# A change to a kernel

A Trainium2 kernel in raw Bass for eight cores. Each change is traced through the code before it is run; then its result is given, and at the end why.

## The inputs

The reference program's inputs, by name, type and shape, before any split over the cores:

~~~text
L0_attn_x: float32 [8, 2048, 1024]
L0_attn_Wq: float32 [1024, 1024]
L0_attn_Wk: float32 [1024, 1024]
L0_attn_Wv: float32 [1024, 1024]
L0_attn_Wo: float32 [1024, 1024]
L0_ffn_ln_gamma: float32 [1024]
L0_ffn_ln_beta: float32 [1024]
L0_ffn_fc1_q: int32 [1024, 4096]
L0_ffn_fc1_scales: float32 [8, 4096]
L0_ffn_fc1_bias: float32 [4096]
L0_ffn_fc2_q: int32 [4096, 1024]
L0_ffn_fc2_scales: float32 [32, 1024]
L0_ffn_fc2_bias: float32 [1024]
~~~

## The kernel

This version passes the check below. Parts that the changes do not touch are left out, as marked.

~~~python
import numpy as np
from contextlib import ExitStack
import concourse.bass as bass
import concourse.mybir as mybir
from concourse.bass_utils import run_bass_kernel_spmd
F32 = mybir.dt.float32
BF16 = mybir.dt.bfloat16
I32 = mybir.dt.int32
AF = mybir.ActivationFunctionType
ALU = mybir.AluOpType
P = 128
T = 2048
D = 1024
FF = 4096
TB = 512
NTB = 4
NP = 8
NU = 32
NSUB = 16
EPS_LN = 1e-5
EPS_PHI = 1e-6
EPS_DEN = 1e-6
CLIP = 32.0
V_O = 0
QB_O = 4160
KB_O = 5184
AM_O = 6208
KN_O = 7232
ST_O = 7744
TQ_O = 8264
TK_O = 8776
OS_O = 9288
PO_O = [10312, 12104]
PD_O = [13896, 16384]
WQ_O = 0
WK_O = 2048
WV_O = 4096
SG_O = 6144
WO_O = 8192
NM_O = 18432
RT_O = [8192, 12288]
PO2_O = [8192, 9984]
PD2_O = [12288, 14336]
RW_N = 19456
XD_O = [0, 4096]
XR_O = 16384
SE_O = 14336
W1_O = [0, 3584]
YO_O = [7168, 9216]
YT_O = 11264
U1_O = 13312
W2_O = [8192, 10240]
ZA_O = 12288
ZB_O = 15360
FX_O = 14336
XB_O = 15872
PR = [(0, 0), (1, 1), (4, 4), (3, 3), (5, 5), (6, 2), (2, 6)]
YQ = [(0, 0), (1, 1), (0, 1), (1, 0)]
PLAST = [None, 0, 1, 4, 3, 5, 6]
CHUNKS = [("q", 0, 0), ("k", 0, 0), ("v", 0, 0), ("v", 0, 1)]
# ... lines 61 to 65 left out
CI = {c: i for i, c in enumerate(CHUNKS)}
NCH = len(CHUNKS)
def cast_slots():
    out = {u: [] for u in range(NU)}
    for p in range(1, NP):
        s = 4 * (p - 1) + (1 if p == 1 else 0)
        out[s] += [CI["q", p, 0], CI["k", p, 0]]
        if p % 2 == 0:
            out[s + 1] += [CI["v", p // 2, 0], CI["v", p // 2, 1]]
    for j in range(8):
        out[26 + j // 2].append(CI["o", j, 0])
    return out
SPLIT = cast_slots()
NPAIR = 2 * NSUB
def prep_at(k):
    if k % 2 == 0 or k == 1:
        return 0
    return 1 if k < 28 else 2
def po_at(k):
    return 1 if k % 2 == 1 and 3 <= k < 26 else 0
def same_place(at, k):
    return max([j for j in range(k) if at(j) == at(k)], default=None)
NST = 2 * NSUB
def fin_step(g):
    return [2 * (g - 18), 2 * (g - 18) + 1] if 18 <= g < 26 else []
def z_tile(k):
    return k % 8, 1 - k // 8
def z_after(r):
    n = [0, 1, 1, 1, 2, 1, 1, 1, 2, 1, 1, 1, 2, 1]
    return range(sum(n[:r]), sum(n[:r + 1]))
def build_nc():
    nc = bass.Bass("TRN2", target_bir_lowering=False)
    def dram(nm, shape, dt=F32, kind="ExternalInput"):
        return nc.dram_tensor(nm, shape, dt, kind=kind).ap()
# ... lines 100 to 115 left out
    o_sc = dram("o_sc", [NP, NTB, P, 1024], BF16, kind="Internal")
    w1_sc = dram("w1_sc", [2 * NSUB, P, 3584], BF16, kind="Internal")
    w2_sc = dram("w2_sc", [2 * NSUB, P, 2048], BF16, kind="Internal")
    s_sc = dram("s_sc", [8, NTB, P, TB], kind="Internal")
    r_sc = dram("r_sc", [2, 4, P, 2048], kind="Internal")
    h_sc = dram("h_sc", [4, P, 7168], BF16, kind="Internal")
    es = ExitStack()
    sbuf = lambda nm, shape, dt=F32: es.enter_context(nc.sbuf_tensor(nm, shape, dt))
    sem = lambda nm: es.enter_context(nc.semaphore(nm))
    with es:
        RX = sbuf("RX", [P, 16384])
        RH = sbuf("RH", [P, 16384])
        RW = sbuf("RW", [P, RW_N])
# ... lines 129 to 134 left out
        BN = sbuf("BN", [P, 12])
        MV = sbuf("MV", [P, 32])
        AV = sbuf("AV", [P, 32])
        NW = sbuf("NW", [P, 32])
        SR = sbuf("SR", [P, 48])
        LT = sbuf("LT", [P, 32])
        DN = sbuf("DN", [P, 16])
        PS = es.enter_context(nc.psum_tensor("PS", [P, 4096], F32))
        XB = RX[:].bitcast(BF16)
        HB = RH[:].bitcast(BF16)
        WB = RW[:].bitcast(BF16)
        HI = RH[:].bitcast(I32)
        WI = RW[:].bitcast(I32)
        def rh(o, n):
            return RH[:, o:o + n]
        def rw(o, n):
            return RW[:, o:o + n]
        def rx(o, n):
            return RX[:, o:o + n]
        def bank(b, o=0, n=512):
            return PS[:, 512 * b + o:512 * b + o + n]
        def hi_t(R, tb, kt, o=0, n=512):
            a = tb * 8192 + kt * 1024 + o
            return R[:, a:a + n]
        def lo_t(R, tb, kt, o=0, n=512):
            a = tb * 8192 + kt * 1024 + 512 + o
            return R[:, a:a + n]
        def split_at(ci):
            kind, i, c = CHUNKS[ci]
            if kind == "q":
                h = 2 * (WQ_O + 1024 * (i % 2))
            elif kind == "k":
                h = 2 * (WK_O + 1024 * (i % 2))
            elif kind == "o":
                h = 2 * (WO_O + 1024 * i)
            else:
                h = 2 * WV_O + 1024 * c
                return h, h + 2048
            return h, h + 1024
        def pd(k, kind, o, n):
            at = prep_at(k)
            if at == 2:
                if kind == 0:
                    return rw(WV_O + o, n)
                return rw(WQ_O + o, n) if o < 1024 else rw(WK_O + o - 1024, n)
            if at == 1:
                return rw(PD2_O[kind] + o, n)
            return rw(PD_O[1] + o, n) if kind else rh(PD_O[0] + o, n)
        def pint(k, kind):
            at = prep_at(k)
            if at == 0 and kind == 0:
                return HI[:, PD_O[0]:PD_O[0] + 1024]
            o = [PD_O, PD2_O, [WV_O, WQ_O]][at][kind]
            return WI[:, o:o + 1024]
        def po(k, kind, o, n):
            if po_at(k):
                a = 2 * PO2_O[kind] + o
                return WB[:, a:a + n]
            a = 2 * PO_O[kind] + o
            return HB[:, a:a + n]
        def rt(b, tt):
            return rw(RT_O[b % 2] + 1024 * tt, 1024)
        def zt(H, nt, blk):
            t = 8 * (1 - blk) + nt
            if H == 0:
                return rx(512 * t, 512)
            return rx(ZA_O + 512 * t, 512) if t < 8 else rw(ZB_O + 512 * (t - 8), 512)
        def fx(e, o):
            if e < 8:
                return rx(1024 * e + o, 512)
            if e < 11:
                return rw(W1_O[0] + 1024 * (e - 8) + o, 512)
            return rh(1024 * (e - 11) + o, 512)
        def ybank(g, m):
            return (7 * g + m) % 3
        def st(j):
            return ST_O + 65 * (j % 8)
        def v_at(b, tt):
            return V_O + (4 * b + tt) * 260
# ... lines 214 to 227 left out
        pdq = [sem("pdq%d" % i) for i in range(2)]
        psm = sem("psm")
        phi = [sem("phi%d" % i) for i in range(2)]
        plo = [sem("plo%d" % i) for i in range(2)]
        pst = [[sem("pst%d%d" % (i, j)) for j in range(2)] for i in range(2)]
        qd = sem("qd")
        kd = sem("kd")
        vd = sem("vd")
        ad = sem("ad")
        ktd = sem("ktd")
        bd = sem("bd")
        cd = sem("cd")
        dd = sem("dd")
        qmn = sem("qmn")
        qln = sem("qln")
        qev = sem("qev")
        kmn = sem("kmn")
        kln = sem("kln")
        kev = sem("kev")
        vev = sem("vev")
        kne = sem("kne")
        aev = sem("aev")
        sev = sem("sev")
        nev = sem("nev")
        ohi = sem("ohi")
        olo = sem("olo")
        ost = [sem("ost%d" % i) for i in range(2)]
        orl = [sem("orl%d" % i) for i in range(NTB)]
        wod = sem("wod")
        wev = sem("wev")
        sst = [sem("sst%d" % i) for i in range(2)]
        hrl = sem("hrl")
        hxl = [sem("hxl%d" % i) for i in range(2)]
        hsb = sem("hsb")
        hxr = sem("hxr")
        hxh = sem("hxh")
        h2x = sem("h2x")
        h2s = sem("h2s")
        hmu = sem("hmu")
        htm = sem("htm")
        hhi = sem("hhi")
        hlo = sem("hlo")
        hos = sem("hos")
        hrd = [sem("hrd%d" % i) for i in range(7)]
        w1l = [sem("w1l%d" % i) for i in range(2)]
        w2l = [sem("w2l%d" % i) for i in range(2)]
        ypd = sem("ypd")
        ycp = sem("ycp")
        yad = sem("yad")
        ysl = sem("ysl")
        yhi = sem("yhi")
        yop = sem("yop")
        zd = sem("zd")
        zev = sem("zev")
        zxl = sem("zxl")
        zxa = sem("zxa")
        fpl = sem("fpl")
        fpg = sem("fpg")
        fpo = sem("fpo")
        fps = sem("fps")
        fxl = [sem("fxl%d" % i) for i in range(16)]
# ... lines 289 to 293 left out
        LDC = 16 * 6
        block = es.enter_context(nc.Block())
        @block.sync
        def _(sync):
            def load_x_rows(b):
                for tt in range(4):
                    if b >= 2:
                        sync.wait_ge(thd, 8 * (b - 1))
                    r = 4 * b + tt
                    sync.dma_start(out=rt(b, tt), in_=x_in[r * P:(r + 1) * P, :]
                                   ).then_inc(xnl[r], 16)
            def load_chunk(ci):
                kind, i, c = CHUNKS[ci]
                if ci >= 2:
                    sync.wait_ge(wlo, ci - 1)
                src = {"q": wq, "k": wk, "v": wv, "o": wo}[kind]
                sync.dma_start(out=rw(SG_O + 1024 * (ci % 2), 1024),
                               in_=src[i][:, 1024 * c:1024 * c + 1024]
                               ).then_inc(wsl[ci % 2], 16)
# ... lines 313 to 328 left out
            def keep_prep(k):
                for kind in range(2):
                    sync.wait_ge(plo[kind], k + 1)
                    dst, n = [(w1_sc, 3584), (w2_sc, 2048)][kind]
                    sync.dma_start(out=dst[k], in_=po(k, kind, 0, n)
                                   ).then_inc(pst[kind][k % 2], 16)
# ... lines 335 to 349 left out
            for u in range(NU):
# ... lines 351 to 361 left out
                if u < 28:
                    sync.wait_ge(olo, u + 1)
                    sync.dma_start(out=o_sc[p, b],
                                   in_=HB[:, 2 * OS_O + 1024 * (u % 2):
                                          2 * OS_O + 1024 * (u % 2) + 1024]
                                   ).then_inc(ost[u % 2], 16)
                if p == 7:
                    sync.wait_ge(kd, 28 + b + 1)
                    sync.wait_ge(ost[b % 2], 16 * ((24 + b) // 2 + 1))
                    sync.dma_start(
                        out=XB[:, b * 8192:b * 8192 + 7 * 1024]
                        .rearrange("r (p w) -> r p w", p=7),
                        in_=o_sc[0:7, b].rearrange("p r w -> r p w")
                    ).then_inc(orl[b], 16)
            keep_prep(NPAIR - 1)
            def load_h(n):
                H, k = divmod(n, 4)
                if k == 0:
                    if H == 0:
                        for kind in range(2):
                            sync.wait_ge(plo[kind], NPAIR)
                        sync.wait_ge(dd, NU)
                        sync.wait_ge(st2, 48)
                    else:
                        sync.wait_ge(hmu, 4)
                    for j in range(3):
                        sync.dma_start(
                            out=rw(XR_O + 1024 * j, 1024),
                            in_=st_sc[j:j + 1, 1024 * H:1024 * H + 1024]
                            .partition_broadcast(P)).then_inc(hrl, 16)
                if n == 0:
                    sync.wait_ge(kd, NU)
                elif n == 1:
                    sync.wait_ge(vd, 64)
                    sync.wait_ge(wlo, NCH)
                else:
                    sync.wait_ge(hlo, n - 1)
                d = XD_O[n % 2]
                src = xt.rearrange("(j k r) t -> k r j t", j=2, k=4)[k]
                t = 1024 * H
                sync.dma_start(out=rw(d + 512, 1024).rearrange("r (j t) -> r j t", j=2),
                               in_=src[:, :, t:t + 512]).then_inc(hxl[n % 2], 16)
                sync.dma_start(out=rw(d, 3072).rearrange("r (j w) -> r j w", j=2)[:, :, 0:512],
                               in_=src[:, :, t + 512:t + 1024]).then_inc(hxl[n % 2], 16)
            def keep_2x(n):
                H, k = divmod(n, 4)
                sync.wait_ge(h2x, n + 1)
                sync.dma_start(out=r_sc[H, k], in_=rw(XD_O[n % 2] + 2048, 2048)
                               ).then_inc(h2s, 16)
            def load_w1(g):
                o = 2 * W1_O[g % 2]
                i = 2 * (g % NSUB)
                sync.dma_start(out=WB[:, o:o + 7168].rearrange("r (c w) -> r c w", c=2),
                               in_=w1_sc[i:i + 2].rearrange("c r w -> r c w")
                               ).then_inc(w1l[g % 2], 16)
            load_h(0)
            load_h(1)
            keep_2x(0)
            for n in range(8):
                if n + 1 < 8:
                    keep_2x(n + 1)
                if n >= 4:
                    sync.wait_ge(hlo, n + 1)
                    sync.dma_start(out=h_sc[n - 4], in_=XB[:, 0:7168]).then_inc(hos, 16)
                if n + 2 < 8:
                    load_h(n + 2)
                if n >= 6:
                    for j in range(2):
                        sync.wait_ge(pst[0][j], 16 * (NPAIR // 2))
                    load_w1(n - 6)
            def load_w2(g):
                o = 2 * W2_O[g % 2]
                i = 2 * (g % NSUB)
                sync.dma_start(out=XB[:, o:o + 4096].rearrange("r (c w) -> r c w", c=2),
                               in_=w2_sc[i:i + 2].rearrange("c r w -> r c w")
                               ).then_inc(w2l[g % 2], 16)
            def load_2x(H, k):
                nt, blk = z_tile(k)
                if 16 * H + k >= 1:
                    sync.wait_ge(zxa, 16 * H + k)
                o = 512 * (2 * blk + nt // 4)
                sync.dma_start(out=rh(XB_O, 512), in_=r_sc[H, nt % 4][:, o:o + 512]
                               ).then_inc(zxl, 16)
            def load_fp(f):
                nt, blk = z_tile(f)
                if f >= 1:
                    sync.wait_ge(fps, 16 * f)
                sync.dma_start(out=rh(FX_O, 512), in_=xt[nt * P:nt * P + P, TB * blk:TB * blk + TB]
                               ).then_inc(fpl, 16)
                sync.dma_start(out=rh(FX_O + 512, 512), in_=s_sc[nt, blk]).then_inc(fpl, 16)
            def keep_fp(f):
                nt, blk = z_tile(f)
                sync.wait_ge(fpo, f + 1)
                sync.dma_start(out=outt[nt * P:nt * P + P, TB * blk:TB * blk + TB],
                               in_=rh(FX_O, 512)).then_inc(fps, 16)
            def load_last(e):
                nt, blk = z_tile(e)
                sync.dma_start(out=fx(e, 0),
                               in_=xt[nt * P:nt * P + P, 1024 + TB * blk:1024 + TB * blk + TB]
                               ).then_inc(fxl[e], 16)
                sync.dma_start(out=fx(e, 512), in_=s_sc[nt, 2 + blk]).then_inc(fxl[e], 16)
            for j in range(2):
                sync.wait_ge(pst[1][j], 16 * (NPAIR // 2))
            sync.wait_ge(h2s, 16 * 8)
            sync.wait_ge(wod, 32)
            load_w2(0)
            load_w2(1)
            for g in range(NST):
                H, i = divmod(g, NSUB)
                if 4 <= i < 12:
                    load_2x(H, 2 * (i - 4))
                    load_2x(H, 2 * (i - 4) + 1)
                if g == NSUB:
                    for j in range(2):
                        sync.wait_ge(sst[j], 16 * 16)
                for f in fin_step(g):
                    load_fp(f)
                    keep_fp(f)
                if g == NSUB - 1:
                    sync.wait_ge(hos, 16 * 4)
                    for m in range(7):
                        sync.wait_ge(ypd, 7 * g + m + 1)
                        o = 512 * PR[m][1]
                        for lo in range(2):
                            sync.dma_start(
                                out=HB[:, 0:4 * 7168].rearrange("r (k w) -> r k w", k=4)[
                                    :, :, o + 3584 * lo:o + 3584 * lo + 512],
                                in_=h_sc[:, :, o + 3584 * lo:o + 3584 * lo + 512]
                                .rearrange("k r w -> r k w")).then_inc(hrd[m], 16)
                if 1 <= g < NST - 1:
                    sync.wait_ge(zd, 16 * g)
                    load_w2(g + 1)
                if g + 2 < NST:
                    sync.wait_ge(ypd, 7 * (g + 1))
                    load_w1(g + 2)
                if g == NST - 3:
                    sync.wait_ge(fps, 16 * 16)
                    for e in range(8):
                        load_last(e)
                if g == NST - 2:
                    sync.wait_ge(ypd, 7 * (g + 1))
                    for e in range(8, 11):
                        load_last(e)
            sync.wait_ge(ypd, 7 * NST)
            for e in range(11, 16):
                load_last(e)
            for e in range(16):
                nt, blk = z_tile(e)
                if e in (13, 15):
                    sync.wait_ge(oed, e // 2 - 5)
                else:
                    sync.wait_ge(oev, 14 if e == 14 else e + 1)
                sync.dma_start(out=outt[nt * P:nt * P + P, 1024 + TB * blk:1024 + TB * blk + TB],
                               in_=zt(1, nt, blk)).then_inc(fst, 16)
# ... lines 516 to 518 left out
        def _(gpsimd):
            def split_lo(ci):
                h, l = split_at(ci)
                gpsimd.wait_ge(whi, ci + 1)
                gpsimd.tensor_tensor(WB[:, l:l + 1024], rw(SG_O + 1024 * (ci % 2), 1024),
                                     WB[:, h:h + 1024], ALU.subtract).then_inc(wlo, 1)
            def p_sums(k):
                a = lambda o: pd(k, 0, o, 256)
                gpsimd.wait_ge(pdq[0], k + 1)
                gpsimd.tensor_tensor(a(1024), a(0), a(768), ALU.add)
                gpsimd.tensor_tensor(a(1536), a(256), a(0), ALU.subtract)
                gpsimd.drain()
                gpsimd.tensor_tensor(a(1280), a(1024), a(256), ALU.subtract)
                gpsimd.drain()
                gpsimd.tensor_tensor(a(1792), a(512), a(1280), ALU.subtract).then_inc(psm, 1)
            def p_lo(k):
                for kind in range(2):
                    gpsimd.wait_ge(phi[kind], k + 1)
                    o, n = [(256, 1792), (0, 1024)][kind]
                    gpsimd.tensor_tensor(po(k, kind, n, n), pd(k, kind, o, n), po(k, kind, 0, n),
                                         ALU.subtract).then_inc(plo[kind], 1)
            def h_sub(n):
                d = XD_O[n % 2]
                gpsimd.wait_ge(hxl[n % 2], 32 * (n // 2 + 1))
                gpsimd.wait_ge(hrl, 48 * (n // 4 + 1))
                a = rw(d + 512, 1024).rearrange("r (j t) -> r j t", j=2)
                b = rw(d, 3072).rearrange("r (j w) -> r j w", j=2)[:, :, 0:512]
                for j, t in ((0, a), (1, b)):
                    m = rw(XR_O + 512 * j, 512).unsqueeze(1).broadcast_to([P, 2, TB])
                    gpsimd.tensor_tensor(t, t, m, ALU.subtract).then_inc(hsb, 1)
            def h_op(n, lo):
                R, o = (HB, 7168 * n) if n < 4 else (XB, 0)
                return R[:, o + 3584 * lo:o + 3584 * lo + 3584]
            def h_lo(n):
                gpsimd.wait_ge(hhi, n + 1)
                gpsimd.tensor_tensor(h_op(n, 1)[:, 1536:3584], rw(XD_O[n % 2] + 2048, 2048),
                                     h_op(n, 0)[:, 1536:3584], ALU.subtract).then_inc(hlo, 1)
            for ci in range(4):
                split_lo(ci)
            for u in range(NU):
                if u >= 1:
                    p_lo(u - 1)
                for ci in SPLIT[u]:
                    split_lo(ci)
                p_sums(u)
                if u == 3:
                    gpsimd.wait_ge(rst, 4)
                    with nc.allow_non_contiguous_dma(reason="token statistics to rows"):
                        for k in range(3):
                            gpsimd.dma_start(
                                out=st_sc[k].rearrange("(i r) -> r i", r=P),
                                in_=SR[:, 16 * k:16 * k + 16]).then_inc(st2, 16)
            p_lo(NU - 1)
            h_sub(0)
            h_sub(1)
            for n in range(8):
                h_lo(n)
                if n + 2 < 8:
                    h_sub(n + 2)
            def y_lo(g, q):
                i, blk = YQ[q]
                y = 2 * YO_O[g % 2] + 1024 * (2 * i + blk)
                gpsimd.wait_ge(yhi, 4 * g + q + 1)
                gpsimd.tensor_tensor(WB[:, y + 512:y + 1024], rw(YT_O + 512 * q, 512),
                                     WB[:, y:y + 512], ALU.subtract).then_inc(yop, 1)
            for g in range(NST):
                y_lo(g, 0)
                for f in fin_step(g):
# ... lines 587 to 589 left out
                    gpsimd.wait_ge(fpl, 32 * (f + 1))
                    gpsimd.tensor_tensor(z, z, rh(FX_O + 512, 512), ALU.mult)
                    gpsimd.drain()
                    gpsimd.tensor_tensor(rh(FX_O, 512), rh(FX_O, 512), z, ALU.add
                                         ).then_inc(fpo, 1)
                for q in range(1, 4):
# ... lines 596 to 602 left out
        def _(vector):
            def newton(y, a, t, out):
                vector.tensor_tensor(t, y, y, ALU.mult)
                vector.drain()
                vector.tensor_tensor(t, t, a, ALU.mult)
                vector.drain()
                vector.tensor_scalar(t, t, -0.5, 1.5, ALU.mult, ALU.add)
                vector.drain()
                vector.tensor_tensor(out, t, y, ALU.mult)
                vector.drain()
            def row_sums(b, tt):
                i = 4 * b + tt
                vector.wait_ge(xnl[i], 16)
                xn = rt(b, tt)
                vector.bn_stats(BN[:, 0:6], xn[:, 0:512])
                vector.bn_stats(BN[:, 6:12], xn[:, 512:1024])
                vector.drain()
                vector.bn_aggr(MV[:, 2 * i:2 * i + 2], BN[:])
                vector.drain()
            def row_vars(b):
                mv = MV[:, 8 * b:8 * b + 8].rearrange("r (i k) -> r i k", k=2)
                a = AV[:, 8 * b:8 * b + 8]
                vector.tensor_scalar_add(a[:, 0:4].unsqueeze(2), mv[:, :, 1:2], EPS_LN)
                vector.drain()
                vector.scalar_tensor_tensor(a[:, 4:8].unsqueeze(2), a[:, 0:4].unsqueeze(2),
                                            EPS_LN, mv[:, :, 1:2], ALU.mult, ALU.add)
                vector.tensor_copy(SR[:, 4 * b:4 * b + 4].unsqueeze(2), mv[:, :, 0:1])
                vector.drain()
                vector.engine_nop().then_inc(lst, 1)
# ... lines 632 to 645 left out
            def row_stats(b):
                for tt in range(4):
                    row_sums(b, tt)
                row_vars(b)
                row_norm(b)
            def x_lo(b):
                for kt in range(8):
                    vector.wait_ge(xhi, 8 * b + kt + 1)
                    vector.tensor_tensor(lo_t(XB, b, kt), bank(6 + kt % 2), hi_t(XB, b, kt),
                                         ALU.subtract).then_inc(xlo, 1)
            def p_dequant(k, kind):
                vector.wait_ge(pql[kind][k % 2], 32 * (k // 2 + 1))
                vector.scalar_tensor_tensor(pd(k, kind, 0, 1024), pint(k, kind), -128.0,
                                            pd(k, kind, 1024, 1024), ALU.add, ALU.mult
                                            ).then_inc(pdq[kind], 1)
            def min_q(u):
                vector.wait_ge(qd, u + 1)
                vector.tensor_scalar_min(rh(TQ_O, 512), bank(0), CLIP).then_inc(qmn, 1)
            def max_q(u):
                vector.wait_ge(qln, u + 1)
                if u >= 2:
                    vector.wait_ge(cd, 2 * (u - 2) + 2)
                vector.scalar_tensor_tensor(
                    rh(QB_O + 512 * (u % 2), 512), rh(TQ_O, 512), EPS_PHI, bank(0),
                    ALU.add, ALU.max).then_inc(qev, 1)
            def min_k(u):
                vector.wait_ge(kd, u + 1)
                vector.tensor_scalar_min(rh(TK_O, 512), bank(1), CLIP).then_inc(kmn, 1)
            def max_k(u):
                vector.wait_ge(kln, u + 1)
                if u >= 2:
                    vector.wait_ge(ktd, u - 1)
                vector.scalar_tensor_tensor(
                    rh(KB_O + 512 * (u % 2), 512), rh(TK_O, 512), EPS_PHI, bank(1),
                    ALU.add, ALU.max).then_inc(kev, 1)
            def masks(u):
                if u >= 1:
                    vector.wait_ge(cd, 2 * u)
                for i in range(2):
                    vector.wait_ge(ad, 2 * u + i + 1)
                    vector.tensor_tensor(rh(AM_O + 512 * i, 512), bank(3 + i), mask[:],
                                         ALU.mult).then_inc(aev, 1)
            def states(u):
                b = u % 4
                for c in range(4):
# ... lines 691 to 696 left out
                    for h in range(2):
# ... lines 698 to 700 left out
                        if j == 1:
                            vector.tensor_copy(new, src)
                        else:
                            vector.tensor_tensor(new, RH[r0:r1, st(j - 1):st(j - 1) + 65],
                                                 src, ALU.add)
# ... lines 706 to 728 left out
            def o_parts(u):
                p, b = divmod(u, 4)
                if p == 7:
                    return hi_t(XB, b, 7), lo_t(XB, b, 7)
                o = 2 * OS_O + 1024 * (u % 2)
                return HB[:, o:o + 512], HB[:, o + 512:o + 1024]
            def o_lo(u):
                h, l = o_parts(u)
                vector.wait_ge(ohi, u + 1)
                vector.tensor_tensor(l, bank(5), h, ALU.subtract).then_inc(olo, 1)
            def h_unit(n):
                k = n % 4
                d = XD_O[n % 2]
                a = rw(d + 512, 1024).rearrange("r (j t) -> r j t", j=2)
                b = rw(d, 3072).rearrange("r (j w) -> r j w", j=2)[:, :, 0:512]
                for j, t in ((0, a), (1, b)):
                    vector.wait_ge(hsb, 2 * n + j + 1)
                    m = rw(XR_O + 1024 + 512 * j, 512).unsqueeze(1).broadcast_to([P, 2, TB])
                    inst = vector.scalar_tensor_tensor(
                        rw(d + 2048 + 1024 * j, 1024).rearrange("r (j t) -> r j t", j=2),
                        t, 2.0, m, ALU.mult, ALU.mult)
                    if j == 1:
                        inst.then_inc(h2x, 1)
                vector.drain()
                for j, t in ((0, a), (1, b)):
                    m = rw(XR_O + 2048 + 512 * j, 512).unsqueeze(1).broadcast_to([P, 2, TB])
                    inst = vector.tensor_tensor(t, t, m, ALU.mult)
                    if j == 1:
                        inst.then_inc(hmu, 1)
                vector.drain()
                for j in range(2):
                    kt = k + 4 * j
                    h = rw(d + 1024 * j, 1024)
                    inst = vector.tensor_scalar(h, h, gs[:, kt:kt + 1], bs[:, kt:kt + 1],
                                                ALU.mult, ALU.add)
                inst.then_inc(hxr, 1)
                R, o = (HB, 7168 * n) if n < 4 else (XB, 0)
                vector.wait_ge(hxh, n + 1)
                vector.tensor_tensor(R[:, o + 3584:o + 5120], rw(d + 512, 1536), R[:, o:o + 1536],
                                     ALU.subtract)
                vector.wait_ge(h2s, 16 * (n + 1))
                vector.tensor_tensor(rw(d + 2048, 512), rw(d, 512), rw(d + 512, 512),
                                     ALU.subtract)
                vector.tensor_tensor(rw(d + 3072, 512), rw(d + 1536, 512), rw(d, 512),
                                     ALU.subtract)
                vector.drain()
                vector.tensor_tensor(rw(d + 2560, 512), rw(d + 1536, 512), rw(d + 2048, 512),
                                     ALU.subtract)
                vector.drain()
                vector.tensor_tensor(rw(d + 3584, 512), rw(d + 1024, 512), rw(d + 2560, 512),
                                     ALU.subtract).then_inc(htm, 1)
            vector.memset(rh(V_O, 4160).rearrange("r (g e) -> r g e", e=65)[:, :, 64:65], 1.0)
            row_stats(0)
            x_lo(0)
            row_stats(1)
            vector.wait_ge(ldc, LDC)
            min_q(0)
            max_q(0)
            min_k(0)
            max_k(0)
            x_lo(1)
            row_stats(2)
            for u in range(NU):
                nu = u + 1
                masks(u)
                if nu < NU:
                    min_q(nu)
# ... lines 796 to 818 left out
            def z_add(s, k):
                H = s // NSUB
# ... lines 821 to 824 left out
                vector.wait_ge(zd, zi + 1)
                if s % NSUB == 0:
                    if zi == 0:
                        vector.wait_ge(hos, 16 * 4)
                    vector.tensor_scalar(z, src, 1.0, b2s[:, nt:nt + 1], ALU.mult, ALU.add
                                         ).then_inc(zev, 1)
                else:
                    vector.wait_ge(zev, zi - 15)
                    vector.tensor_tensor(z, src, z, ALU.add).then_inc(zev, 1)
            def y_sum(g, a):
                m = [1, 2, 3, 4, 3, 5, 6][a]
                q = {0: 0, 4: 1, 5: 2, 6: 3}
                with_ = [0, 0, 1, 1, 2, 3, 2][a]
                to = rw(YT_O + 512 * q[a], 512) if a in q else rw(
                    U1_O + 512 * {1: 1, 2: 3, 3: 2}[a], 512)
                vector.wait_ge(ypd, 7 * g + m + 1)
                if with_ == 0:
                    vector.wait_ge(ycp, g + 1)
                else:
                    vector.wait_ge(yad, 7 * g + [None, 2, 4, 3][with_])
                if g >= 1:
                    if a in q:
                        vector.wait_ge(yop, 4 * g - 4 + q[a] + 1)
                    else:
                        vector.wait_ge(yad, 7 * g)
                vector.tensor_tensor(to, bank(ybank(g, m)), rw(U1_O + 512 * with_, 512), ALU.add
                                     ).then_inc(yad, 1)
            def add_2x(H, k):
                nt, blk = z_tile(k)
                vector.wait_ge(zxl, 16 * (16 * H + k + 1))
                vector.drain()
                vector.tensor_tensor(zt(H, nt, blk), zt(H, nt, blk), rh(XB_O, 512), ALU.add
                                     ).then_inc(zxa, 1)
                vector.drain()
            def g_mul(e):
                nt, blk = z_tile(e)
                z = zt(1, nt, blk)
                vector.wait_ge(gsi, e + 1)
                vector.wait_ge(fxl[e], 32)
                vector.tensor_tensor(z, z, fx(e, 512), ALU.mult).then_inc(gmu, 1)
                if e in (13, 15):
                    vector.wait_ge(gmu, e + 1)
                    vector.tensor_tensor(z, z, fx(e, 0), ALU.add).then_inc(oed, 1)
            for g in range(NST):
                for r in range(14):
# ... lines 870 to 872 left out
                    if g >= 1:
                        for k in z_after(r):
                            z_add(g - 1, k)
                    if 4 <= g % NSUB < 12 and r in (5, 11):
                        add_2x(g // NSUB, 2 * (g % NSUB - 4) + r // 6)
            for k in range(16):
                z_add(NST - 1, k)
# ... lines 880 to 884 left out
        def _(scalar):
            def split_hi(ci):
# ... lines 887 to 900 left out
                scalar.wait_ge(wsl[ci % 2], 16 * (ci // 2 + 1))
                scalar.copy(WB[:, h:h + 1024], rw(SG_O + 1024 * (ci % 2), 1024)
                            ).then_inc(whi, 1)
            def root(b):
                scalar.wait_ge(lst, b + 1)
                scalar.activation(LT[:, 8:16], AV[:, 8 * b:8 * b + 8], AF.Ln)
                scalar.drain()
                scalar.activation(LT[:, 0:8], LT[:, 8:16], AF.Exp, scale=-0.5
                                  ).then_inc(lse, 1)
            def x_hi(b):
                for kt in range(8):
                    scalar.wait_ge(thd, 8 * b + kt + 1)
                    scalar.copy(hi_t(XB, b, kt), bank(6 + kt % 2)).then_inc(xhi, 1)
            def p_hi(k):
                j = same_place(po_at, k)
                for kind in range(2):
                    if kind == 0:
                        scalar.wait_ge(psm, k + 1)
                    else:
                        scalar.wait_ge(pdq[1], k + 1)
                    if j is not None:
# ... lines 922 to 924 left out
                    o, n = [(256, 1792), (0, 1024)][kind]
                    scalar.copy(po(k, kind, 0, n), pd(k, kind, o, n)).then_inc(phi[kind], 1)
            def soft(done, tmp, at, u, landed):
                scalar.wait_ge(done, u + 1)
                scalar.activation(rh(at, 512), rh(at, 512), AF.Exp)
                scalar.drain()
                scalar.activation(rh(at, 512), rh(at, 512), AF.Ln, bias=1.0
                                  ).then_inc(landed, 1)
            def v_out(v, tt):
                g, b = divmod(v, 4)
                scalar.wait_ge(vd, 4 * v + tt + 1)
                if g >= 1:
                    scalar.wait_ge(cd, 2 * (8 * (g - 1) + 4 + b + 1))
                scalar.copy(rh(v_at(b, tt), 260).rearrange("r (h e) -> r h e", e=65)[:, :, 0:64],
                            bank(2, 0, 256).rearrange("r (h e) -> r h e", e=64)
                            ).then_inc(vev, 1)
            def k_rows(u):
                scalar.wait_ge(ktd, u + 1)
                if u >= 1:
                    scalar.wait_ge(bd, 2 * u)
                scalar.copy(rh(KN_O, 512), bank(5)).then_inc(kne, 1)
            def o_hi(u):
                p, b = divmod(u, 4)
                scalar.wait_ge(dd, u + 1)
                if p == 7:
                    h = hi_t(XB, b, 7)
                else:
                    if u >= 2:
                        scalar.wait_ge(ost[u % 2], 16 * (u // 2))
                    o = 2 * OS_O + 1024 * (u % 2)
                    h = HB[:, o:o + 512]
                scalar.copy(h, bank(5)).then_inc(ohi, 1)
            def wo_out(i):
                scalar.wait_ge(wod, i + 1)
                if i < 2:
                    scalar.wait_ge(plo[0], NPAIR - 1)
                else:
                    scalar.wait_ge(sst[i % 2], 16 * (i // 2))
                scalar.copy(rh(SE_O + 512 * (i % 2), 512), bank(i % 4)).then_inc(wev, 1)
            def s_keep(i):
                tb, jt = divmod(i, 8)
                scalar.wait_ge(wev, i + 1)
                scalar.dma_start(out=s_sc[jt, tb], in_=rh(SE_O + 512 * (i % 2), 512)
                                 ).then_inc(sst[i % 2], 16)
            def h_x(n):
                scalar.wait_ge(hxr, n + 1)
                if n == 0:
                    scalar.wait_ge(cd, 2 * NU)
                    scalar.wait_ge(sev, NU)
                    scalar.wait_ge(qev, NU)
                    scalar.wait_ge(kev, NU)
                    scalar.wait_ge(nev, NU)
                    for j in range(2):
                        scalar.wait_ge(ost[j], 16 * 14)
                        for kind in range(2):
                            scalar.wait_ge(pst[kind][j], 16 * (NPAIR // 2))
                if n == 4:
                    scalar.wait_ge(wod, 8)
                if n >= 5:
                    scalar.wait_ge(hos, 16 * (n - 4))
                R, o = (HB, 7168 * n) if n < 4 else (XB, 0)
                scalar.copy(R[:, o:o + 1536], rw(XD_O[n % 2] + 512, 1536)).then_inc(hxh, 1)
            def h_t(n):
                R, o = (HB, 7168 * n) if n < 4 else (XB, 0)
                scalar.wait_ge(htm, n + 1)
                scalar.copy(R[:, o + 1536:o + 3584], rw(XD_O[n % 2] + 2048, 2048)).then_inc(hhi, 1)
            root(0)
            split_hi(0)
            split_hi(1)
            x_hi(0)
            root(1)
            split_hi(2)
            split_hi(3)
            soft(qmn, 0, TQ_O, 0, qln)
            soft(kmn, 0, TK_O, 0, kln)
            x_hi(1)
            for tt in range(4):
                v_out(0, tt)
                if tt == 1:
                    root(2)
            for u in range(NU):
                nu = u + 1
                nv = nu < NU and (nu // 4) % 2 == 0
                v = 4 * (nu // 8) + nu % 4
                if nv:
                    v_out(v, 0)
                k_rows(u)
                if nv:
                    v_out(v, 1)
                if nu < NU:
                    soft(qmn, 0, TQ_O, nu, qln)
                if nv:
                    v_out(v, 2)
                for ci in SPLIT[u]:
# ... lines 1019 to 1039 left out
            def copy_p(g):
                scalar.wait_ge(ypd, 7 * g + 1)
                if g >= 1:
                    scalar.wait_ge(yad, 7 * (g - 1) + 2)
                scalar.copy(rw(U1_O, 512), bank(ybank(g, 0))).then_inc(ycp, 1)
            def y_silu(g, q):
                i, blk = YQ[q]
                t = rw(YT_O + 512 * q, 512)
                f = 2 * (g % NSUB) + i
                y = 2 * YO_O[g % 2] + 1024 * (2 * i + blk)
                scalar.wait_ge(yad, 7 * g + [1, 5, 6, 7][q])
# ... lines 1051 to 1054 left out
                if g == 0 and q == 0:
                    scalar.wait_ge(hlo, 8)
                scalar.copy(WB[:, y:y + 512], t).then_inc(yhi, 1)
            for g in range(NST):
                copy_p(g)
                y_silu(g, 0)
                for f in fin_step(g):
                    nt, blk = z_tile(f)
                    z = zt(0, nt, blk)
                    scalar.wait_ge(zxa, 16)
                    scalar.wait_ge(zev, 16 * NSUB)
                    scalar.activation(z, z, AF.Silu, scale=0.5).then_inc(fpg, 1)
                for q in range(1, 4):
# ... lines 1068 to 1076 left out
        def _(tensor):
            def mm3(out, lh, ll, rh_, rl, start, stop):
                tensor.matmul(out, lh, rh_, start=start, stop=False)
                tensor.matmul(out, lh, rl, start=False, stop=False)
                return tensor.matmul(out, ll, rh_, start=False, stop=stop)
            def proj_q(u, half):
# ... lines 1083 to 1089 left out
                for kt in range(4 * half, 4 * half + 4):
                    inst = mm3(bank(0), WB[:, w + 128 * kt:w + 128 * kt + 128],
                               WB[:, w + 1024 + 128 * kt:w + 1024 + 128 * kt + 128],
                               hi_t(XB, b, kt), lo_t(XB, b, kt),
                               start=(kt == 0), stop=(kt == 7))
                if half == 1:
                    inst.then_inc(qd, 1)
            def proj_k(u, half):
# ... lines 1098 to 1104 left out
                for kt in range(4 * half, 4 * half + 4):
                    inst = mm3(bank(1), WB[:, w + 128 * kt:w + 128 * kt + 128],
                               WB[:, w + 1024 + 128 * kt:w + 1024 + 128 * kt + 128],
                               hi_t(XB, b, kt), lo_t(XB, b, kt),
                               start=(kt == 0), stop=(kt == 7))
                if half == 1:
                    inst.then_inc(kd, 1)
            def proj_v(v, tt):
# ... lines 1113 to 1118 left out
                for kt in range(8):
                    inst = mm3(bank(2, 0, 256), hi_t(XB, b, kt, 128 * tt, 128),
                               lo_t(XB, b, kt, 128 * tt, 128),
                               WB[:, w + 256 * kt:w + 256 * kt + 256],
                               WB[:, w + 2048 + 256 * kt:w + 2048 + 256 * kt + 256],
                               start=(kt == 0), stop=(kt == 7))
                inst.then_inc(vd, 1)
            def scores(u):
# ... lines 1127 to 1142 left out
                for c in range(4):
                    inst = tensor.transpose(bank(5, 128 * c, 128), rh(k + 128 * c, 128), ident[:])
                inst.then_inc(ktd, 1)
            def state_steps(u):
# ... lines 1147 to 1152 left out
                for c in range(4):
                    if not (b == 3 and c == 3):
                        inst = tensor.matmul(
                            bank(6 + c // 2, 130 * (c % 2), 130), rh(KN_O + 128 * c, 128),
                            rh(v_at(b, c) + 130 * (p % 2), 130), start=True, stop=True)
                    if c % 2 == 1:
                        inst.then_inc(bd, 1)
                    if b == 3 and c == 2:
                        pass
            def outputs(u):
# ... lines 1163 to 1166 left out
                for c in range(4):
                    first = b == 0 and c == 0
                    for h in range(2):
                        inst = tensor.matmul(
                            bank(6 + h, 65 * c, 65), rh(AM_O + 512 * h + 128 * c, 128),
                            rh(v_at(b, c) + 130 * (p % 2) + 65 * h, 65),
                            start=True, stop=first)
                    for h in range(2):
# ... lines 1175 to 1183 left out
            def turn(u):
                tensor.wait_ge(nev, u + 1)
                for c in range(4):
                    inst = tensor.transpose(bank(5, 128 * c, 128), rw(NM_O + 128 * c, 128),
                                            ident[:])
                inst.then_inc(dd, 1)
            def wo_mm(i, half):
                tb, jt = divmod(i, 8)
                if half == 0:
                    tensor.wait_ge(wlo, CI["o", jt, 0] + 1)
                    tensor.wait_ge(orl[tb], 16)
                    tensor.wait_ge(olo, 28 + tb + 1)
                    if i == 0:
                        tensor.wait_ge(qev, NU)
# ... lines 1198 to 1201 left out
                    elif i == 3:
                        tensor.wait_ge(aev, 2 * NU)
                    else:
                        tensor.wait_ge(wev, i - 3)
                w = 2 * (WO_O + 1024 * jt)
                for kt in range(4 * half, 4 * half + 4):
                    inst = mm3(bank(i % 4), WB[:, w + 128 * kt:w + 128 * kt + 128],
                               WB[:, w + 1024 + 128 * kt:w + 1024 + 128 * kt + 128],
                               hi_t(XB, tb, kt), lo_t(XB, tb, kt),
                               start=(kt == 0), stop=(kt == 7))
                if half == 1:
                    inst.then_inc(wod, 1)
            def turn_x(b):
                tensor.wait_ge(hrw, 4 * b + 4)
                for kt in range(8):
                    if 8 * b + kt >= 2:
                        tensor.wait_ge(xlo, 8 * b + kt - 1)
                    for tt in range(4):
                        inst = tensor.transpose(
                            bank(6 + kt % 2, 128 * tt, 128),
                            rt(b, tt)[:, 128 * kt:128 * kt + 128], ident[:])
                    inst.then_inc(thd, 1)
# ... lines 1224 to 1232 left out
            for u in range(NU):
# ... lines 1234 to 1236 left out
                if nu < NU:
                    proj_q(nu, 0)
                else:
                    wo_mm(0, 0)
                if nv:
# ... lines 1242 to 1245 left out
                if nu < NU:
                    proj_q(nu, 1)
                else:
                    wo_mm(0, 1)
                state_steps(u)
                if nu < NU:
                    proj_k(nu, 0)
                else:
                    wo_mm(1, 0)
                if nv:
# ... lines 1256 to 1259 left out
                if nu < NU:
                    proj_k(nu, 1)
                else:
                    wo_mm(1, 1)
                turn(u)
# ... lines 1265 to 1269 left out
            def y_half(g, r):
# ... lines 1271 to 1274 left out
                if r % 2 == 0:
                    h, n = divmod(7 * g + m - 3, 7)
                    if h < 0:
                        if m == 0:
                            tensor.wait_ge(wev, 32)
                    elif n == 0:
                        tensor.wait_ge(ycp, h + 1)
                    else:
                        tensor.wait_ge(yad, 7 * h + PLAST[n] + 1)
                    if g == NSUB:
                        tensor.wait_ge(hrd[m], 32)
                w = 2 * W1_O[g % 2]
                for k in range(2 * (r % 2), 2 * (r % 2) + 2):
# ... lines 1288 to 1291 left out
                    inst = mm3(bank(ybank(g, m)), WB[:, a:a + 128],
                               WB[:, a + 1792:a + 1792 + 128],
                               HB[:, x:x + 512], HB[:, x + 3584:x + 3584 + 512],
                               start=(k == 0), stop=(k == 3))
                if r % 2 == 1:
                    inst.then_inc(ypd, 1)
            def z_mm(s, k):
# ... lines 1299 to 1307 left out
                for i in range(2):
                    a = 2 * W2_O[s % 2] + 2048 * i + 128 * nt
                    y = 2 * YO_O[s % 2] + 1024 * (2 * i + blk)
                    inst = mm3(bank(3 + zi % 5), XB[:, a:a + 128], XB[:, a + 1024:a + 1024 + 128],
                               WB[:, y:y + 512], WB[:, y + 512:y + 1024],
                               start=(i == 0), stop=(i == 1))
# ... lines 1314 to 1323 left out
def _maskw():
    import ml_dtypes
    tril = (np.arange(P)[:, None] <= np.arange(P)[None, :])
    return np.concatenate([tril] * 4, axis=1).astype(ml_dtypes.bfloat16)
_BUILT = {}
_QUAD = ((1, 0), (0, 0), (0, 1), (1, 1))
def _w1_parts(a, rows):
    a = a.reshape(2, 2, 2, rows, NSUB, 2, P)
    a = np.stack([a[j, :, :, :, :, i] for i, j in _QUAD])
    return a.transpose(4, 1, 3, 0, 2, 5).reshape(NSUB, 2, rows, 1024)
def _prep(w1, w2, rows):
    return np.ascontiguousarray(np.stack([w1.reshape(NPAIR, rows, 1024),
                                          w2.reshape(NPAIR, rows, 1024)]))
# ... lines 1337 to 1342 left out
    def by_rows(w, n):
        w = f32(w).reshape(D // n, n, 8, P)
        return np.ascontiguousarray(w.transpose(0, 3, 2, 1).reshape(D // n, P, 8 * n))
# ... lines 1346 to 1366 left out
~~~

## The check

Each version is built for the chip and then run in the instruction-level simulator with its race detector on. The run must end, and the outputs must be finite and agree with the reference within bounds. A version can fail by a data race, a semaphore race, a deadlock, NaN or inf, wrong values, a read of memory that it has not written, or a refusal by the build. The simulator fills memory that was never written with NaN and refuses most reads of bytes that still belong to an earlier tile.

## Change 1, to the kernel above

~~~diff
--- before.py
+++ after.py
@@ -255,7 +255,7 @@
         orl = [sem("orl%d" % i) for i in range(NTB)]
         wod = sem("wod")
         wev = sem("wev")
-        sst = [sem("sst%d" % i) for i in range(2)]
+        sst = [sem("sst%d" % i) for i in range(4)]
         hrl = sem("hrl")
         hxl = [sem("hxl%d" % i) for i in range(2)]
         hsb = sem("hsb")
@@ -422,7 +422,8 @@
                     keep_2x(n + 1)
                 if n >= 4:
                     sync.wait_ge(hlo, n + 1)
-                    sync.dma_start(out=h_sc[n - 4], in_=XB[:, 0:7168]).then_inc(hos, 16)
+                    sync.dma_start(out=h_sc[n - 4], in_=XB[:, 7168 * (n % 2):7168 * (n % 2) + 7168]
+                                   ).then_inc(hos, 16)
                 if n + 2 < 8:
                     load_h(n + 2)
                 if n >= 6:
@@ -472,8 +473,8 @@
                     load_2x(H, 2 * (i - 4))
                     load_2x(H, 2 * (i - 4) + 1)
                 if g == NSUB:
-                    for j in range(2):
-                        sync.wait_ge(sst[j], 16 * 16)
+                    for j in range(4):
+                        sync.wait_ge(sst[j], 16 * 8)
                 for f in fin_step(g):
                     load_fp(f)
                     keep_fp(f)
@@ -547,7 +548,7 @@
                     m = rw(XR_O + 512 * j, 512).unsqueeze(1).broadcast_to([P, 2, TB])
                     gpsimd.tensor_tensor(t, t, m, ALU.subtract).then_inc(hsb, 1)
             def h_op(n, lo):
-                R, o = (HB, 7168 * n) if n < 4 else (XB, 0)
+                R, o = (HB, 7168 * n) if n < 4 else (XB, 7168 * (n % 2))
                 return R[:, o + 3584 * lo:o + 3584 * lo + 3584]
             def h_lo(n):
                 gpsimd.wait_ge(hhi, n + 1)
@@ -762,7 +763,7 @@
                     inst = vector.tensor_scalar(h, h, gs[:, kt:kt + 1], bs[:, kt:kt + 1],
                                                 ALU.mult, ALU.add)
                 inst.then_inc(hxr, 1)
-                R, o = (HB, 7168 * n) if n < 4 else (XB, 0)
+                R, o = (HB, 7168 * n) if n < 4 else (XB, 7168 * (n % 2))
                 vector.wait_ge(hxh, n + 1)
                 vector.tensor_tensor(R[:, o + 3584:o + 5120], rw(d + 512, 1536), R[:, o:o + 1536],
                                      ALU.subtract)
@@ -956,16 +957,16 @@
                 scalar.copy(h, bank(5)).then_inc(ohi, 1)
             def wo_out(i):
                 scalar.wait_ge(wod, i + 1)
-                if i < 2:
+                if i < 4:
                     scalar.wait_ge(plo[0], NPAIR - 1)
                 else:
-                    scalar.wait_ge(sst[i % 2], 16 * (i // 2))
-                scalar.copy(rh(SE_O + 512 * (i % 2), 512), bank(i % 4)).then_inc(wev, 1)
+                    scalar.wait_ge(sst[i % 4], 16 * (i // 4))
+                scalar.copy(rh(SE_O + 512 * (i % 4), 512), bank(i % 4)).then_inc(wev, 1)
             def s_keep(i):
                 tb, jt = divmod(i, 8)
                 scalar.wait_ge(wev, i + 1)
-                scalar.dma_start(out=s_sc[jt, tb], in_=rh(SE_O + 512 * (i % 2), 512)
-                                 ).then_inc(sst[i % 2], 16)
+                scalar.dma_start(out=s_sc[jt, tb], in_=rh(SE_O + 512 * (i % 4), 512)
+                                 ).then_inc(sst[i % 4], 16)
             def h_x(n):
                 scalar.wait_ge(hxr, n + 1)
                 if n == 0:
@@ -980,12 +981,14 @@
                             scalar.wait_ge(pst[kind][j], 16 * (NPAIR // 2))
                 if n == 4:
                     scalar.wait_ge(wod, 8)
-                if n >= 5:
-                    scalar.wait_ge(hos, 16 * (n - 4))
-                R, o = (HB, 7168 * n) if n < 4 else (XB, 0)
+                if n == 5:
+                    scalar.wait_ge(wod, 16)
+                if n >= 6:
+                    scalar.wait_ge(hos, 16 * (n - 5))
+                R, o = (HB, 7168 * n) if n < 4 else (XB, 7168 * (n % 2))
                 scalar.copy(R[:, o:o + 1536], rw(XD_O[n % 2] + 512, 1536)).then_inc(hxh, 1)
             def h_t(n):
-                R, o = (HB, 7168 * n) if n < 4 else (XB, 0)
+                R, o = (HB, 7168 * n) if n < 4 else (XB, 7168 * (n % 2))
                 scalar.wait_ge(htm, n + 1)
                 scalar.copy(R[:, o + 1536:o + 3584], rw(XD_O[n % 2] + 2048, 2048)).then_inc(hhi, 1)
             root(0)
~~~

### Trace

1. The hunks, in order.
 - `sst` grows from two to four semaphores.
 - sync's store to `h_sc[n - 4]` reads `XB[:, 7168*(n%2) ...]` instead of always offset 0. It still increments the single `hos`.
 - The `g == NSUB` wait covers four `sst` at `16 * 8` each.
 - `h_op` (gpsimd) and `h_unit` (vector) take offset `7168*(n%2)` for n ≥ 4.
 - `wo_out` and `s_keep` rotate over four `SE_O` slots of 512 in RH, using `sst[i % 4]`.
 - `h_x` waits `wod` 16 at n = 5 and `hos` `16*(n-5)` from n = 6. `h_x` and `h_t` take the new offset.

2. `sst` counts. i runs 0..31, so each of the four semaphores gets 8 stores, which is 128. The wait at `g == NSUB` asks for 16·8 = 128, so it agrees. At i = 4, `wo_out` waits `sst[0]` ≥ 16, which is store 0. At i = 18 it waits `sst[2]` ≥ 64, which is stores 2, 6, 10 and 14. At i = 31 it waits `sst[3]` ≥ 112, which is stores 3 to 27. Store i follows `wo_out(i)` through `wev`, so two stores of one `sst[j]` are never in flight before the wait that separates them. This part is sound.

3. Bytes of the `SE_O` slots. The slots start at 14336, 14848, 15360 and 15872, and the last ends at 16384, the end of RH. Earlier owner: `PD_O[0]` = 13896 with 2048 columns reaches 15944, so it overlaps the new slots 2 and 3. `prep_at` gives place 0 to even k and k = 1, the last being k = 30. `plo[0]` ≥ `NPAIR - 1` = 31 means `p_lo(30)` has read it, and k = 31 sits at place 2. The guard now covers i < 4, so the first writes to all four slots are ordered behind that reader.

4. Later owners of those columns. The h operands in HB take 4·7168 = 28672 bf16, that is 14336 floats, which ends exactly at `SE_O`. `FX_O` uses 14336..15360 through `load_fp`, first at g = 18, after the `sst` wait at g = 16. `XB_O` = 15872..16384 is the new slot 3. `load_2x` writes `rh(XB_O, 512)` from g = 4, because `if 4 <= i < 12` holds there with H = 0. Is store 31, which reads slot 3, finished by then?
 - Before g = 4, sync waits `pst[1]`, `h2s`, `wod` ≥ 32, `zd` and `ypd`, none of which counts an `sst`.
 - `load_2x(0, 0)` has no `zxa` wait, since 16·0+0 is not ≥ 1.
 - `ypd` carries `wev` 32 through the tensor engine, but that orders the scalar copy into the slot, not the DMA that reads it out.
 - `wo_out(31)` only proves `sst[3]` ≥ 112.
 - The `sst` wait at g = 16 comes twelve steps later.
So the printed lines do not order the read by store 31 and the write by `load_2x(0, 0)`. Before the change the two slots ended at 15360, clear of `XB_O`. Scalar's lines 1019 to 1039 are left out, so an unseen wait there cannot be excluded.

5. Bytes of the h slots in XB. n = 4 and 6 use 0..7168, and n = 5 and 7 use 7168..14336. In XB, token block tb holds 8192·tb..8192·tb+8192. Slot 1 therefore spans blocks 0 and 1, ending below 16384. `wo_mm` for blocks 0 and 1 is i = 0..15, so `wod` ≥ 16 closes n = 5, and `wod` ≥ 8 closes n = 4, which touches block 0 only. `W2_O[0]` = 8192 floats starts at bf16 16384, beyond slot 1. The first `z_add` waits `hos` 64 before writing `zt(0)`, which begins at float 0.

6. All users agree on the offset: `h_x`, `h_unit`, `h_t`, `h_lo` and the store all have `7168 * (n % 2)` for n ≥ 4. The widths of 1536, 2048 and 3584 are unchanged, and so are the engines and dtypes.

7. Could `wod` ≥ 16 at n = 5 block for ever? `wo_mm(15)` waits `wev` 12, so scalar must have run `wo_out(11)` before `h_x(5)`. That interleaving is in the left-out part, so it cannot be decided here.

8. Order on `hos`. Two stores can now precede a reuse. Where must `h_t(n-1)` stand relative to `h_x(n)` on scalar? In the old code `h_x(5)` waited `hos` 16, which needs store 4. Store 4 needs `hlo` 5, then `hhi` 5, then `h_t(4)`. That version ran, so `h_t(4)` came before `h_x(5)`; the same chain puts `h_t(5)` before `h_x(6)` and `h_t(6)` before `h_x(7)`. These calls are not moved by the diff.

9. The new trip n = 6: `scalar.wait_ge(hos, 16)` is meant to say that store 4 has read slot 0. What must happen before store 5 is issued?
 - On sync, store 4 is issued after `hlo` ≥ 5. Then `load_h(6)` follows, then `keep_2x(6)`, which waits `h2x` ≥ 7, then `hlo` ≥ 6.
 - `h2x` 7 is incremented in `h_unit(6)` before that unit's `hxh` wait, so it needs only load 6, `h_sub(6)` and the earlier units.
 - `hlo` 6 needs `h_t(5)`, which scalar has passed before `h_x(6)`; `h_x(5)` now waits `wod` 16 instead of `hos`.
So no wait on `hos` lies between the issue of store 4 and that of store 5.

10. Both stores add 16 to the same `hos`. Does issue on one queue rank them? The Trainium skill's DMA page says no: completion is not FIFO per issuing engine, each engine posts its own +1, and two DMAs in flight on one semaphore can satisfy a wait before the first has landed. For example, 8 increments from store 4 and 8 from store 5 give 16. `h_x(6)` may then copy into `XB[:, 0:1536]` while store 4 is still reading slot 0. In the old code, `h_x(n)` waited for store n-1 before operand n could be made, so only one store was ever open.

11. n = 7 repeats it: `hos` ≥ 32 is meant for stores 4 and 5, but store 6 needs `hlo` 7 and `h2x` 8, neither gated by this wait. The wait for 64 at `g == NSUB - 1` and in `z_add` is for the total and stays exact.

12. Weighing. The `hos` wait at n = 6 can be met by increments of two different stores on any schedule that the code allows, and it comes in the layer-input phase. The overlap of slot 3 with `XB_O` (step 4) is a plain data race but lies later, at g = 4 of the MLP. The first fault met should be the ambiguous wait on `hos`, a semaphore race. A report of the resulting memory overlap instead is the main alternative.

Verdict before the run: it fails with a semaphore race (chance of passing: 4 in 100).

### Result

The version failed with a data race.

~~~text
RaceCondition: Single-core race (core 0)
WRITE(RH) without proper synchronization with prior op READ(RH) that updates sst3 to 128, but this WRITE only waited on sst3 >= 112. Both are SDMA packets (numbered per (queue, engine) ring, over the whole run, in the order their producers registered them): prior is packets on HWDGE queue of Activation (qActDynamicHW) engines 0,1,2,3,4,5,6,7,8,9,10,11,12,13,14,15 (#31 on engine 0); current is packets on HWDGE queue of SP (qSPDynamicHW) engines 0,1,2,3,4,5,6,7,8,9,10,11,12,13,14,15 (#323 on engine 0): different DMA queues, and nothing but a waited semaphore orders packets across queues. Remedy: [cut]
Prior Instruction I-7392 : ACT DMACopy out=[dt.float32@s_sc_set+2031616:[[512, 128], [1, 512]]] in=[dt.float32@RH_set+15872:[[16384, 128], [1, 512]]] queue=qActDynamicHW mode=Copy oob_is_err=True cce_op=AluOpType.bypass single_packet=False ant_dge_precooked=True  update:S[sst3]+=16
Current Instruction I-610 :  SP DMACopy out=[dt.float32@RH_set+15872:[[16384, 128], [1, 512]]] in=[dt.float32@r_sc_set+1024:[[2048, 128], [1, 512]]] queue=qSPDynamicHW mode=Copy oob_is_err=True cce_op=AluOpType.bypass single_packet=False ant_dge_precooked=True  update:S[zxl]+=16
~~~

## Trying a fix

Step 4 found it: I-7392 is store 31 reading slot 3 at RH+15872, and I-610 is `load_2x(0, 0)` writing `XB_O` with only `sst3` >= 112 known. Sync needs 128 first. Steps 9 to 11's shared `hos` count is mended too, by ordering the `h_sc` stores.

~~~diff
--- before.py
+++ after.py
@@ -423,4 +423,6 @@
                 if n >= 4:
                     sync.wait_ge(hlo, n + 1)
+                    if n >= 5:
+                        sync.wait_ge(hos, 16 * (n - 4))
                     sync.dma_start(out=h_sc[n - 4], in_=XB[:, 7168 * (n % 2):7168 * (n % 2) + 7168]
                                    ).then_inc(hos, 16)
@@ -470,4 +472,6 @@
             for g in range(NST):
                 H, i = divmod(g, NSUB)
+                if g == 4:
+                    sync.wait_ge(sst[3], 16 * 8)
                 if 4 <= i < 12:
                     load_2x(H, 2 * (i - 4))
~~~

Eight stores bring `sst[3]` to exactly 128, so the first `XB_O` load follows the last read of slot 3; only that slot meets `XB_O`. Store n to `h_sc` now follows the full count of store n-1, making both `hos` waits unambiguous. Neither wait depends on later sync work, so a deadlock is unlikely. Slots 0 to 2 keep the wait at `g == NSUB`. What remains is a second conflict in left-out lines. Chance of passing: 90 in 100.

The patched version passed the check.

The run confirms the `sst[3]` wait at `g == 4`, not tested alone; nothing ran on a chip. It cures the reported race. "making both `hos` waits unambiguous" is false: the full `hxl` counts of loads 6 and 7 already put stores 4 and 5 before stores 5 and 6. The `hos` hunk is more order than needed: it takes away the possible overlap of stores 6 and 7, and the run proves no need for it.

## Why change 1 failed

The rule is in the message: between different queues, only a waited semaphore orders packets. The Trainium skill's DMA page likewise orders DMAs only by a full completion count. Before the change the two slots shared no column with `XB_O`, so the wait at `g == NSUB` was early enough. On a chip, not run, a late store could send `XB_O` data into `s_sc`, so the hazard is real, though the distance may usually hide it.

The trace in hindsight. Step 4 found the exact pair and values, but step 12 ranked it second. The false steps are 10 and 11, with 12 built on them. The line of step 9, "no wait on `hos` lies between the issue of store 4 and that of store 5", holds, but step 9 did not ask what load 6 proves. The skill page's rule about two DMAs sharing a semaphore was applied to a pair that is never open: the same page says that an engine's increment lands only after every earlier write from that engine.

Whether store 5 can count before the wait at n = 6 is met depends on scalar's order. Store 5 needs `hlo` 6, so `hhi` 6 from `h_t(5)`. Step 8 inferred `h_t(5)` before `h_x(6)` from the old waits, and printed lines bear that out: the old wait for `hos` 32 in `h_x(6)` needed store 5, hence `h_t(5)`. Store 5 may thus be issued before the wait at n = 6, but not before store 4 has landed. It needs `h2x` 7, so the full `hxl` count of load 6, which sync issues after store 4 on the same queue and which, with 128 partitions like the store, runs on the same 16 engines. Store 6 needs load 7, issued after store 5, in the same way.

The try took over the mistake of steps 10 and 11. The failing version's message names `sst3` and says nothing of `hos`, though its run had reached the MLP, after the h stores.

To carry over. When staging slots are added to a buffer, list every later owner of the new columns and check that its first write is ordered after the last DMA that reads them. If that DMA is on another queue, the order can come from its full completion count, or from that of a later DMA on its queue that runs on the same engines, waited for directly or through a chain of waits, but a semaphore for the compute write into the slot does not cover that read.
